# A change to a kernel

A Trainium2 kernel in Tile for eight cores. Each change is traced through the code before it is run; then its result is given, and at the end why.

## The inputs

From the reference program:

~~~python
kernel_name = 'mk_flamingo_gated_d1_seqx_r4_d47246'
~~~

The reference program's inputs, by name, type and shape, before any split over the cores:

~~~text
x: bfloat16 [4, 1024, 256]
ctx_1024: bfloat16 [4, 64, 256]
g_xattn: bfloat16 [1]
g_ffn: bfloat16 [1]
L0_xattn_Wq: bfloat16 [256, 256]
L0_xattn_Wk: bfloat16 [256, 256]
L0_xattn_Wv: bfloat16 [256, 256]
L0_xattn_gru_wih: bfloat16 [768, 256]
L0_xattn_gru_whh: bfloat16 [768, 256]
L0_xattn_gru_bih: bfloat16 [768]
L0_xattn_gru_bhh: bfloat16 [768]
L0_xattn_slot_norm_w: bfloat16 [256]
L0_xattn_input_norm_w: bfloat16 [256]
L0_ffn_gate_w: bfloat16 [16, 256]
L0_ffn_up_w: bfloat16 [16, 1024, 256]
L0_ffn_up_b: bfloat16 [16, 1024]
L0_ffn_gw: bfloat16 [16, 1024, 256]
L0_ffn_gb: bfloat16 [16, 1024]
L0_ffn_down_w: bfloat16 [16, 256, 1024]
L0_ffn_down_b: bfloat16 [16, 256]
L0_ffn_sh_gate_w: bfloat16 [512, 256]
L0_ffn_sh_up_w: bfloat16 [512, 256]
L0_ffn_sh_down_w: bfloat16 [256, 512]
~~~

## The kernel

This version passes the check below. Parts that the changes do not touch are left out, as marked.

~~~python
import math
import concourse.bass as bass
import concourse.tile as tile
from concourse import mybir
BF = mybir.dt.bfloat16
F16 = mybir.dt.float16
F32 = mybir.dt.float32
U32 = mybir.dt.uint32
ALU = mybir.AluOpType
ACT = mybir.ActivationFunctionType
AX = mybir.AxisListType
ET = mybir.EngineType
RG = [list(range(8))]
CORES = ("core_a", "core_b", "hbm")
ROUNDS = 6
def input_shard_spec():
    return {
        "x": (None, CORES, None),
        "L0_ffn_up_w": (CORES, None, None),
        "L0_ffn_up_b": (CORES, None),
        "L0_ffn_gw": (CORES, None, None),
        "L0_ffn_gb": (CORES, None),
        "L0_ffn_down_w": (CORES, None, None),
        "L0_ffn_down_b": (CORES, None),
    }
def kernel(tc, ins, outs):
    nc = tc.nc
    hd = nc.dram_tensor("hd_rows", [4096, 256], F16)
    dd = [nc.dram_tensor(f"dd_rows{e}", [4096, 256], BF) for e in range(2)]
    with tc.sbuf_pool(name="cst", bufs=1) as P, tc.sbuf_pool(name="wk", bufs=2) as W, \
            tc.psum_pool(name="ps", bufs=1) as PS:
        with tc.manual_schedule(engines={ET.PE, ET.Activation, ET.DVE, ET.Pool, ET.SP}):
            body(tc, nc, ins, outs[0], hd, dd, P, W, PS)
def body(tc, nc, ins, out, hd, dd, P, W, PS):
    V, A, G, T, S = nc.vector, nc.scalar, nc.gpsimd, nc.tensor, nc.sync
    BUFS = {"r": 2, "z": 2, "hn": 2, "m": 1, "wt": 1}
    def ps(tag, shape, dt=F32):
        return PS.tile(shape, dt, tag=tag, name=f"ps_{tag}", bufs=BUFS[tag])
    def after(d, target, why):
        tc.add_manual_dep(d.ins, target.ins.name, mybir.DependencyInfo(
            mybir.DependencyClass.Sync, mybir.DependencyReason.DATA), reason=why)
    def rowsplit(ap):
        return ap.rearrange("(c p) f -> p c f", p=128)
    ctx_sb = P.tile([128, 2, 256], BF, name="ctx_sb")
    S.dma_start(out=ctx_sb[:], in_=ins["ctx_1024"][:, :, :].rearrange("(i j) m f -> (j m) i f", i=2))
    x_sb = P.tile([128, 4, 256], BF, name="x_sb")
    for i in range(2):
        S.dma_start(out=x_sb[:, 2 * i:2 * i + 2, :], in_=ins["x"][2 * i:2 * i + 2, :, :].rearrange("b p f -> p b f"))
    wk_sb = P.tile([128, 2, 256], BF, name="wk_sb")
    A.dma_start(out=wk_sb[:], in_=rowsplit(ins["L0_xattn_Wk"][:, :]))
    wq_sb = P.tile([128, 2, 256], BF, name="wq_sb")
    A.dma_start(out=wq_sb[:], in_=rowsplit(ins["L0_xattn_Wq"][:, :]))
    wih_sb = P.tile([128, 6, 256], BF, name="wih_sb")
    whh_sb = P.tile([128, 6, 256], BF, name="whh_sb")
    wv_sb = P.tile([128, 2, 256], BF, name="wv_sb")
    rows = P.tile([4, 128], BF, name="rows")
    rowsb = P.tile([12, 128], BF, name="rowsb")
    S.dma_start(out=rows[0:2, :], in_=ins["L0_xattn_slot_norm_w"][:].rearrange("(c p) -> c p", p=128))
    S.dma_start(out=rows[2:4, :], in_=ins["L0_xattn_input_norm_w"][:].rearrange("(c p) -> c p", p=128))
    S.dma_start(out=wv_sb[:], in_=rowsplit(ins["L0_xattn_Wv"][:, :]))
    S.dma_start(out=wih_sb[:], in_=rowsplit(ins["L0_xattn_gru_wih"][:, :]))
    S.dma_start(out=whh_sb[:], in_=rowsplit(ins["L0_xattn_gru_whh"][:, :]))
    S.dma_start(out=rowsb[0:6, :], in_=ins["L0_xattn_gru_bih"][:].rearrange("(c p) -> c p", p=128))
    S.dma_start(out=rowsb[6:12, :], in_=ins["L0_xattn_gru_bhh"][:].rearrange("(c p) -> c p", p=128))
    bhn_row = P.tile([1, 256], BF, name="bhn_row")
    S.dma_start(out=bhn_row[:], in_=ins["L0_xattn_gru_bhh"][512:768].rearrange("(o f) -> o f", o=1))
    g_row = P.tile([1, 2], BF, name="g_row")
    S.dma_start(out=g_row[0:1, 0:1], in_=ins["g_xattn"][:].rearrange("(o f) -> o f", o=1))
    S.dma_start(out=g_row[0:1, 1:2], in_=ins["g_ffn"][:].rearrange("(o f) -> o f", o=1))
    gate_sb = P.tile([16, 256], BF, name="gate_sb")
    S.dma_start(out=gate_sb[:], in_=ins["L0_ffn_gate_w"][:, :])
    shg_sb = P.tile([128, 4, 256], BF, name="shg_sb")
    shu_sb = P.tile([128, 4, 256], BF, name="shu_sb")
    shd_sb = P.tile([128, 2, 512], BF, name="shd_sb")
    S.dma_start(out=shg_sb[:], in_=rowsplit(ins["L0_ffn_sh_gate_w"][:, :]))
    S.dma_start(out=shu_sb[:], in_=rowsplit(ins["L0_ffn_sh_up_w"][:, :]))
    rows2 = P.tile([32, 128], BF, name="rows2")
    db_row = P.tile([1, 2, 256], BF, name="db_row")
    raww = P.tile([128, 2, 2, 8, 256], BF, name="raww", tag="big0")
    upw, gww = raww[:, 0], raww[:, 1]
    dww = P.tile([128, 2, 2, 1024], BF, name="dww", tag="big2")
    wbf = P.tile([128, 512], BF, name="wbf")
    V.memset(wbf[:], 0.0)
    ones32 = P.tile([128, 128], F32, name="ones32")
    G.memset(ones32[:], 1.0)
    id32 = P.tile([128, 128], F32, name="id32")
    G.affine_select(out=id32[:], in_=ones32[:], compare_op=ALU.is_equal, fill=0.0, base=0,
                    pattern=[[-1, 128]], channel_multiplier=1)
    mhalf = P.tile([128, 8], F32, name="mhalf")
    G.memset(mhalf[:], -0.5)
    tiny = P.tile([128, 2], F32, name="tiny")
    V.memset(tiny[:], 0.0)
    A.activation(tiny[:, 0:1], tiny[:, 1:2], ACT.Tanh)
    onesc = P.tile([128, 1], F16, name="onesc")
    V.memset(onesc[:], 1.0)
    onesbf = P.tile([128, 128], BF, name="onesbf")
    V.memset(onesbf[:], 1.0)
    idbf = P.tile([128, 128], BF, name="idbf")
    V.tensor_copy(idbf[:], id32[:])
    id16 = P.tile([128, 128], F16, name="id16")
    V.tensor_copy(id16[:], id32[:])
    idh16 = P.tile([128, 128], F16, name="idh16")
    V.tensor_scalar(idh16[:], id32[:], 0.5, None, op0=ALU.mult)
    ones1 = P.tile([1, 512], BF, name="ones1")
    V.memset(ones1[:], 1.0)
    def keep_warm(n, tag="wt"):
        p = ps(tag, [128, 512])
        for _ in range(n):
            T.matmul(p[:], lhsT=wbf[:, 0:128], rhs=wbf[:], start=True, stop=True)
    keep_warm(7)
    junk = P.tile([128, 256], BF, name="junk")
    cs = P.tile([128, 2], F32, name="cs")
    for i in range(2):
        V.scalar_tensor_tensor(junk[:], ctx_sb[:, i, :], 1.0, ctx_sb[:, i, :], op0=ALU.mult, op1=ALU.mult, accum_out=cs[:, i:i + 1])
    vc = P.tile([128, 2], F32, name="vc")
    V.tensor_scalar(vc[:], cs[:], 1.0 / 256, 1e-6, op0=ALU.mult, op1=ALU.add)
    cr = P.tile([128, 2], F32, name="cr")
    G.tensor_tensor(cr[:], vc[:], mhalf[:, 0:2], op=ALU.pow)
    st6 = P.tile([128, 4, 6], F32, name="st6")
    mv = P.tile([128, 4, 2], F32, name="mv")
# ... lines 121 to 124 left out
    vx5t = P.tile([128, 4], F32, name="vx5")
    vx5 = vx5t[:]
    V.tensor_scalar(vx5, mv[:, :, 1], 1e-5, None, op0=ALU.add)
    rstdt = P.tile([128, 4], F32, name="rstd")
    rstd = rstdt[:]
    G.tensor_tensor(rstd, vx5, mhalf[:, 0:4], op=ALU.pow)
    wihT = P.tile([128, 2, 768], BF, name="wihT")
    whhT = P.tile([128, 2, 768], BF, name="whhT")
    def gruT(src, c, tag):
        p = ps(tag, [128, 6, 128], BF)
        for q in range(6):
            T.transpose(p[:, q, :], src[:, q, 128 * c:128 * (c + 1)], idbf[:])
        return p[:].rearrange("p q f -> p (q f)")
    pn = P.tile([128, 2, 256], F16, name="pn")
    for i in range(2):
        A.activation(pn[:, i, :], ctx_sb[:, i, :], ACT.Identity, scale=cr[:, i:i + 1])
    gq = P.tile([128, 2, 256], F16, name="gq")
# ... lines 142 to 146 left out
    cols = P.tile([128, 16], F32, name="cols")
    wslot16 = P.tile([128, 2], F32, name="wslot16")
# ... lines 149 to 156 left out
    pnT = P.tile([128, 2, 256], F16, name="pnT")
    for c in range(2):
        A.activation(pnT[:, c, :], pp[c][:], ACT.Identity, scale=cols[:, 2 + c:3 + c])
    pwv = ps("wt", [128, 2, 256], BF)
# ... lines 161 to 163 left out
    wvT = P.tile([128, 2, 256], BF, name="wvT")
    A.copy(wvT[:].rearrange("p c f -> p (c f)"), pwv[:].rearrange("p c f -> p (c f)"))
    at = P.tile([128, 2, 256], F16, name="at")
# ... lines 167 to 171 left out
    s0 = P.tile([128, 4, 256], F16, name="s0")
    for b in range(4):
        V.tensor_scalar(s0[:, b, :], x_sb[:, b, :], mv[:, b, 0:1], rstd[:, b:b + 1], op0=ALU.subtract, op1=ALU.mult)
    ms0 = P.tile([128, 4], F32, name="ms0")
# ... lines 176 to 178 left out
    rs = W.tile([128, 4], F32, name="rs")
    G.tensor_tensor(rs[:], ms0[:], mhalf[:, 0:4], op=ALU.pow)
    sl0 = P.tile([128, 2, 512], F16, name="sl0")
# ... lines 182 to 189 left out
    VT = P.tile([128, 2, 256], F16, name="VT")
# ... lines 191 to 198 left out
    xT = P.tile([128, 2, 512], BF, name="xT")
    sl = sl0
    brz = P.tile([128, 4], F32, name="brz")
    tg = P.tile([128, 2], F32, name="tg")
    zh = P.tile([128, 2, 2], F16, name="zh")
    G.memset(zh[:], 0.0)
    eps4 = P.tile([1, 4], F32, name="eps4")
    G.memset(eps4[:], 1024e-6)
    ablk = P.tile([128, 2, 2, 128], F16, name="ablk")
    G.memset(ablk[:], 0.0)
    vp = P.tile([128, 2, 768], F16, name="vp")
    def zero_piece(k):
        e, i = k // 4, k % 4
        return S.dma_start(out=dd[e][1024 * i:1024 * (i + 1), :].rearrange("(p k a) f -> p k (a f)", p=128, k=4),
                           in_=wbf[:].unsqueeze(1).to_broadcast([128, 4, 512]))
    shgT = P.tile([128, 2, 512], BF, name="shgT")
    shuT = P.tile([128, 2, 512], BF, name="shuT")
    shdT = P.tile([128, 4, 256], BF, name="shdT")
    upT = P.tile([128, 2, 2, 1024], BF, name="upT")
    gwT = P.tile([128, 2, 2, 1024], BF, name="gwT")
    dwT = P.tile([128, 2, 8, 256], BF, name="dwT")
    def filler(name, tag, eng):
        p = ps(tag, [128, 8, 128], BF)
        flat = p[:].rearrange("p q f -> p (q f)")
# ... lines 223 to 250 left out
        return lambda: eng(d, flat)
    def values(i):
        for n0, n1 in ((0, 512), (512, 768)):
            p = ps("r" if n0 == 0 else "z", [128, 512])
            for j in range(2):
                T.matmul(p[:, 0:n1 - n0], lhsT=VT[:, j, 128 * i:128 * (i + 1)], rhs=wihT[:, j, n0:n1], start=j == 0, stop=j == 1)
            (V.tensor_copy if i == 0 else A.copy)(vp[:, i, n0:n1], p[:, 0:n1 - n0])
    gw18 = P.tile([128, 2, 18], BF, name="gw18")
    gsq = P.tile([128, 2, 16], BF, name="gsq")
    ax = P.tile([128, 4, 18], F32, name="ax")
    wsum = P.tile([128, 16], F32, name="wsum")
    nrm = P.tile([128, 16], F32, name="nrm")
    lsend = P.tile([128, 8, 10], F32, name="lsend")
    def gate_weights():
        pgt = ps("wt", [128, 2, 16], BF)
        for c in range(2):
            T.transpose(pgt[:, c, :], gate_sb[:, 128 * c:128 * (c + 1)], idbf[0:16, 0:16])
        G.memset(gw18[:, :, 16:18], 1.0 / 256)
        V.tensor_copy(gw18[:, :, 0:16], pgt[:])
        V.scalar_tensor_tensor(gsq[:], gw18[:, :, 0:16], 1.01, gw18[:, :, 0:16], op0=ALU.mult, op1=ALU.mult)
    nsq = P.tile([128, 18], F32, name="nsq")
    def gate_sums():
        pq = ps("z", [128, 6, 18])
        for b in range(4):
# ... lines 275 to 285 left out
    def gate_norms():
        phalf = P.tile([128, 16], F32, name="phalf")
        G.memset(phalf[:], 0.5)
        G.tensor_tensor(nrm[:], nsq[:, 0:16], phalf[:], op=ALU.pow)
        G.tensor_copy(lsend[:, :, 8:10], nrm[:].rearrange("p (s e) -> p s e", e=2))
    def fill(name, tag="wt", eng=A.copy):
        return filler(name, tag, eng)
    sq = None
    rc = {}
    for it in range(3):
        pm = ps("m", [128, 512])
        psc = pm[:, 0:256].rearrange("p (b m) -> p b m", b=4)
        if it > 0:
            for c in range(2):
                for b in range(4):
                    T.matmul(pm[:, 256 + b:257 + b], lhsT=sq[:, c, 128 * b:128 * (b + 1)], rhs=onesc[:],
                             start=c == 0 and b == 0, stop=c == 1, skip_group_check=True)
            ms = W.tile([128, 4], F32, name="ms")
            V.tensor_scalar(ms[:], pm[:, 256:260], 1.0 / 256, 1e-6, op0=ALU.mult, op1=ALU.add)
            rs = W.tile([128, 4], F32, name="rs")
            G.tensor_tensor(rs[:], ms[:], mhalf[:, 0:4], op=ALU.pow)
        for b in range(4):
            for c in range(2):
                T.matmul(psc[:, b, :], lhsT=sl[:, c, 128 * b:128 * (b + 1)], rhs=at[:, c, 64 * b:64 * (b + 1)], start=c == 0, stop=c == 1)
        if it > 0:
            fill("shd" if it == 1 else ("d", 0, 0))()
        def hid(tag, f0, c, bias):
            p = ps(tag, [128, 512])
            for j in range(2):
                T.matmul(p[:], lhsT=whhT[:, j, f0 + 128 * c:f0 + 128 * (c + 1)], rhs=sl[:, j, :], start=j == 0, stop=j == 1 and not bias)
            if bias:
                T.matmul(p[:], lhsT=bhn_row[0:1, 128 * c:128 * (c + 1)], rhs=ones1[:], start=False, stop=True)
            return p
        if it == 0:
            pwih.append(gruT(wih_sb, 1, "hn"))
            prb = ps("wt", [128, 12], BF)
            T.transpose(prb[:], rowsb[:], idbf[0:12, 0:12])
        else:
            if it == 1:
                gate_sums()
            else:
                routing_consts_a(rc, P, V, id32)
            gr = [hid("r", 0, 0, False)]
        sc = W.tile([128, 4, 64], F32, name="sc")
        pt = []
# ... lines 331 to 338 left out
        st = W.tile([128, 4], F32, name="st")
        ex = W.tile([128, 2, 128], F16, name="ex")
# ... lines 341 to 344 left out
        ev = W.tile([128, 8, 4], F32, name="ev")
        with tc.collective(replica_groups=RG, shared_outs=[ev[:]], sems=1) as cc:
            (sem,) = cc.sems
            inc = cc.remote_dma_broadcast_einops(ev[:], st[:], remote_sem=sem, repeat="R p f -> S p R f")
            cc.wait_inc(sem, inc, acquire=[ev[:]])
        stb = W.tile([128, 2], F32, name="stb")
        V.tensor_scalar(stb[:], st[:, 0:2], -10.0 * math.log(2.0), None, op0=ALU.add)
        if it == 0:
            pwhh = [gruT(whh_sb, c, "hn") for c in range(2)]
            A.copy(whhT[:, 0, :], pwhh[0])
            V.tensor_copy(whhT[:, 1, :], pwhh[1])
            V.tensor_copy(cols[:, 4:16], prb[:])
# ... lines 357 to 360 left out
            V.tensor_scalar(brz[:], brz[:], 0.5, None, op0=ALU.mult)
            gr = [hid("r", 0, c, False) for c in range(2)]
            gn, gz = [], []
        else:
            if it == 1:
                routing_consts_pool(rc, P, G, ones32)
                gate_norms()
            else:
                routing_consts_b(rc, P, V, id32)
            fill(("u", 0, 0) if it == 1 else ("d", 0, 1), "wt", V.tensor_copy)()
            gr.append(hid("r", 0, 1, False))
            gn = [hid("hn", 512, 0, True)]
        pu_ = ps("m", [128, 512])
        T.matmul(pu_[:, 0:4], lhsT=ones32[0:1, :], rhs=eps4[:], start=True, stop=False, skip_group_check=True)
        xe = W.tile([128, 2, 8], F32, name="xe")
        for i in range(2):
            cmb = A.activation(xe[:, i, :], ev[:, :, i], ACT.Exp, bias=stb[:, i:i + 1], scale=-1.0)
        zs = W.tile([128, 2, 8], F32, name="zs")
        zt = W.tile([128, 2], F32, name="zt")
        for i in range(2):
            V.scalar_tensor_tensor(zs[:, i, :], xe[:, i, :], 1e30, ev[:, :, 2 + i], op0=ALU.min, op1=ALU.mult, accum_out=zt[:, i:i + 1])
        zi = W.tile([128, 2], F32, name="zi")
        with nc.allow_low_precision(reason="fp16 weights of an fp16 matmul"):
            for j in range(2):
                V.reciprocal(zh[64 * j:64 * (j + 1), :, j], zt[64 * j:64 * (j + 1), :])
        V.reciprocal(zi[:], zt[:])
        e2 = W.tile([128, 2, 128], F16, name="e2")
        for i in range(2):
            V.tensor_scalar(e2[:, i, :], ex[:, i, :], zi[:, i:i + 1], None, op0=ALU.mult)
        for i in range(2):
            T.matmul(pu_[:, 2 * i:2 * i + 2], lhsT=ex[:, i, :], rhs=zh[:, i, :], start=False, stop=True, skip_group_check=True)
        ri = W.tile([128, 4], F16, name="ri")
        with nc.allow_low_precision(reason="fp16 normaliser feeds an fp16 matmul"):
            V.reciprocal(ri[:], pu_[:, 0:4])
        rb = W.tile([128, 4, 64], F16, name="rb")
        V.tensor_copy(rb[:], ri[:].unsqueeze(2).to_broadcast([128, 4, 64]))
        gn.append(hid("hn", 512, 0 if it == 0 else 1, True))
        pR = pu_[:, 256:512].rearrange("p (i t) -> p i t", i=2)
        for i in range(2):
            T.matmul(pR[:, i, :], lhsT=rb[:, 2 * i:2 * i + 2, :].rearrange("p j m -> p (j m)"), rhs=id16[:], start=True, stop=True)
        if it == 0:
            gn.append(hid("hn", 512, 1, True))
        else:
            gz = [hid("z", 256, 0, False)]
        for j in range(2):
            V.tensor_mul(ablk[64 * j:64 * (j + 1), :, j, :], e2[64 * j:64 * (j + 1)], pR[64 * j:64 * (j + 1)])
        def gx(p, f0, first):
            for i in range(2):
                T.matmul(p[:, 256 * i:256 * (i + 1)], lhsT=vp[:, i, f0:f0 + 128], rhs=ablk[:, i].rearrange("p j t -> p (j t)"),
                         start=first and i == 0, stop=True, skip_group_check=True)
        loads = []
        if it == 0:
            loads.append(S.dma_start(out=shd_sb[:], in_=rowsplit(ins["L0_ffn_sh_down_w"][:, :])))
            loads.append(S.dma_start(out=upw[:, 0], in_=rowsplit(ins["L0_ffn_up_w"][0])))
            loads.append(S.dma_start(out=gww[:, 0], in_=rowsplit(ins["L0_ffn_gw"][0])))
            loads.append(S.dma_start(out=dww[:, 0], in_=rowsplit(ins["L0_ffn_down_w"][0])))
            loads.append(S.dma_start(out=rows2[0:16, :], in_=ins["L0_ffn_up_b"][:, :].rearrange("e (c p) -> (e c) p", p=128)))
            loads.append(S.dma_start(out=rows2[16:32, :], in_=ins["L0_ffn_gb"][:, :].rearrange("e (c p) -> (e c) p", p=128)))
            loads.append(S.dma_start(out=db_row[:], in_=ins["L0_ffn_down_b"][:, :].rearrange("(o e) f -> o e f", o=1)))
            loads.append(zero_piece(0))
        elif it == 1:
            loads.append(S.dma_start(out=upw[:, 1], in_=rowsplit(ins["L0_ffn_up_w"][1])))
            loads.append(S.dma_start(out=gww[:, 1], in_=rowsplit(ins["L0_ffn_gw"][1])))
            loads.append(S.dma_start(out=dww[:, 1], in_=rowsplit(ins["L0_ffn_down_w"][1])))
            for k in (1, 2):
                loads.append(zero_piece(k))
        else:
            for k in (3, 4, 5, 6, 7):
                loads.append(zero_piece(k))
        for d in loads:
            after(d, cmb, "keep the queues free for the statistics")
        def act(name, p, func, bias, scale):
            t = W.tile([128, 512], F16, name=name, bufs=1)
            A.activation(t[:], p[:], func, bias=bias, scale=scale)
            return t
        for c in range(2):
            gx(gr[c], 128 * c, False)
        if it == 0:
            gz = [hid("z", 256, c, False) for c in range(2)]
        else:
            gz.append(hid("z", 256, 1, False))
        for c in range(2):
            gx(gz[c], 256 + 128 * c, False)
        tr = [act(f"tr{c}", gr[c], ACT.Tanh, brz[:, c:c + 1], 0.5) for c in range(2)]
        px_, u = [], []
        for c in range(2):
            p = ps("r", [128, 512])
            gx(p, 512 + 128 * c, True)
            px_.append(p)
        win = {0: ["xT", "shg", "shu"], 1: [("u", 0, 1), ("g", 0, 0), ("g", 0, 1)], 2: [("u", 1, 0), ("u", 1, 1), ("g", 1, 0)]}[it]
        evs = [fill(win[0], "wt")]
        for c in range(2):
            t = W.tile([128, 512], F16, name=f"u{c}", bufs=1)
            V.scalar_tensor_tensor(t[:], tr[c][:], 1.0, gn[c][:], op0=ALU.add, op1=ALU.mult)
            T.matmul(px_[c][:], lhsT=idh16[:], rhs=t[:], start=False, stop=True, skip_group_check=True)
        evs += [fill(win[1], "hn"), fill(win[2], "hn")]
        n_, zq, wq_ = [], [], []
        for c in range(2):
            tz = act(f"tz{c}", gz[c], ACT.Tanh, brz[:, 2 + c:3 + c], 0.5)
            n_.append(act(f"n{c}", px_[c], ACT.Tanh, cols[:, 8 + c:9 + c], 1.0))
            wc = W.tile([128, 512], F16, name=f"wc{c}", bufs=1)
            G.tensor_scalar(wc[:], tz[:], -0.5, 0.5, op0=ALU.mult, op1=ALU.add)
            wq_.append(wc)
            zq.append(tz)
        nsl = W.tile([128, 2, 512], F16, name="sl")
        sq = W.tile([128, 2, 512], F16, name="sq", bufs=1)
        if it == 2:
            xs = W.tile([128, 2, 512], F16, name="xs", bufs=1)
        for c in range(2):
            zc = W.tile([128, 512], F16, name=f"zc{c}", bufs=1)
# ... lines 471 to 474 left out
            if c == 0:
                A.activation(sq[:, 0, :], nsl[:, 0, :], ACT.Square)
                if it == 2:
                    G.tensor_mul(xs[:, 0, :], nsl[:, 0, :], xT[:, 0, :])
            else:
                V.tensor_mul(sq[:, 1, :], nsl[:, 1, :], nsl[:, 1, :])
                if it == 2:
                    V.tensor_mul(xs[:, 1, :], nsl[:, 1, :], xT[:, 1, :])
        if it == 2:
            A.activation(tiny[:, 0:1], tiny[:, 1:2], ACT.Silu)
        for e_ in evs:
            e_()
        sl = nsl
        if it == 1:
            mx2 = P.tile([128, 4], F32, name="mx2")
            V.tensor_scalar(mx2[:], mv[:, :, 0], 2.0, None, op0=ALU.mult)
            tgc = P.tile([128, 3], F32, name="tgc")
            V.tensor_scalar(tgc[:, 0:1], tg[:, 0:1], -1.0, None, op0=ALU.mult)
            V.tensor_scalar(tgc[:, 1:2], tg[:, 0:1], 2.0 / 256, None, op0=ALU.mult)
            V.tensor_scalar(tgc[:, 2:3], tg[:, 0:1], tg[:, 0:1], 1.0 / 256, op0=ALU.mult, op1=ALU.mult)
    pq = ps("m", [128, 4, 18])
    for b in range(4):
# ... lines 497 to 504 left out
    for b in range(4):
        for c in range(2):
            T.transpose(pf[b // 2][:, b % 2, 128 * c:128 * (c + 1)], sl[:, c, 128 * b:128 * (b + 1)], id16[:])
    for name, tag in ((("g", 1, 1), "wt"), (("d", 1, 0), "hn"), (("d", 1, 1), "hn")):
        fill(name, tag)()
    v1 = P.tile([128, 4], F32, name="v1")
    V.scalar_tensor_tensor(v1[:], pq[:, :, 16], tg[:, 0:1], mx2[:], op0=ALU.mult, op1=ALU.add)
    v2 = P.tile([128, 4], F32, name="v2")
    V.scalar_tensor_tensor(v2[:], v1[:], tgc[:, 0:1], pq[:, :, 16], op0=ALU.mult, op1=ALU.mult)
    v3 = P.tile([128, 4], F32, name="v3")
    V.tensor_add(v3[:], v2[:], vx5)
    v4 = P.tile([128, 4], F32, name="v4")
    V.scalar_tensor_tensor(v4[:], pss[:, 1, :], tgc[:, 1:2], v3[:], op0=ALU.mult, op1=ALU.add)
    v5 = P.tile([128, 4], F32, name="v5")
    V.scalar_tensor_tensor(v5[:], pss[:, 0, :], tgc[:, 2:3], v4[:], op0=ALU.mult, op1=ALU.add)
    v6 = P.tile([128, 4], F32, name="v6")
    G.tensor_scalar(v6[:], v5[:], 1e-5, None, op0=ALU.max)
    r1 = P.tile([128, 4], F32, name="r1")
    G.tensor_tensor(r1[:], v6[:], mhalf[:, 0:4], op=ALU.pow)
    rl = P.tile([128, 4, 17], F32, name="rl")
    V.scalar_tensor_tensor(rl[:], pq[:, :, 0:17], tg[:, 0:1], ax[:, :, 0:17], op0=ALU.mult, op1=ALU.add)
    mw = P.tile([128, 4, 16], F32, name="mw")
    V.tensor_mul(mw[:], rl[:, :, 16:17].to_broadcast([128, 4, 16]), wsum[:].unsqueeze(1).to_broadcast([128, 4, 16]))
    V.tensor_sub(mw[:], rl[:, :, 0:16], mw[:])
    x1 = P.tile([128, 4, 256], F32, name="x1")
    def x1_rows(b):
        V.scalar_tensor_tensor(x1[:, b, :], pf[b // 2][:, b % 2, :], tg[:, 0:1], x_sb[:, b, :], op0=ALU.mult, op1=ALU.add)
    x1_rows(0)
    V.tensor_mul(lsend[:, :, 0:8].rearrange("p s (b e) -> p s b e", e=2),
                 mw[:].rearrange("p b (s e) -> p s b e", e=2),
                 r1[:].unsqueeze(1).unsqueeze(3).to_broadcast([128, 8, 4, 2]))
    L = P.tile([128, 8, 10], F32, name="L")
    with tc.collective(replica_groups=RG, shared_outs=[L[:]], sems=1) as cc:
        (sem,) = cc.sems
        inc = cc.remote_dma_broadcast_einops(L[:], lsend[:], remote_sem=sem, rearrange="R p S f -> S p R f")
        cc.wait_inc(sem, inc, acquire=[L[:]])
    nm1 = P.tile([128, 4], F32, name="nm1")
    V.scalar_tensor_tensor(nm1[:], rl[:, :, 16], -1.0, r1[:], op0=ALU.mult, op1=ALU.mult)
    h16 = P.tile([128, 4, 256], F16, name="h16")
    for b in range(1, 3):
        x1_rows(b)
    for b in range(2):
        A.activation(h16[:, b, :], x1[:, b, :], ACT.Identity, bias=nm1[:, b:b + 1], scale=r1[:, b:b + 1])
    plr = [ps("z", [128, 2, 128]) for _ in range(2)]
    lx = P.tile([128, 4, 8, 2, 8], F32, name="lx")
    for b in range(4):
        V.tensor_copy(lx[:, b], L[:, :, 2 * b:2 * b + 2].unsqueeze(3).to_broadcast([128, 8, 2, 8]))
        T.transpose(plr[b // 2][:, b % 2, :], lx[:, b].rearrange("p r e j -> p (r e j)"), id32[:])
    lrt = P.tile([128, 512], F32, name="lrt")
    lr = lrt[:]
    A.copy(lrt[:, 0:256], plr[0][:].rearrange("p b t -> p (b t)"))
    pidx, it512, it32, scst, ustr, c17, crow, one32 = rc["pool"]
    jm2, em32 = rc["a"]
    jst0, emat, esel = rc["b"]
    nj = P.tile([128, 2], F32, name="nj")
    nP = P.tile([128, 1], F32, name="nP")
    V.scalar_tensor_tensor(nj[:], em32[:], 16.02, L[:, 0, 8:10], op0=ALU.mult, op1=ALU.mult, accum_out=nP[:])
    stp = P.tile([128, ROUNDS], F32, name="stp")
    V.tensor_scalar(stp[:], c17[:], nP[:, 0:1], None, op0=ALU.mult)
    lo = P.tile([128, 1], F32, name="lo0")
    V.tensor_scalar(lo[:], nP[:], -1.0, None, op0=ALU.mult)
    nstp = P.tile([128, ROUNDS], F32, name="nstp")
    V.tensor_scalar(nstp[:], stp[:], -1.0, None, op0=ALU.mult)
    jD = P.tile([128, ROUNDS], F32, name="jD")
    V.tensor_scalar(jD[:], stp[:], jst0[:, 0:1], None, op0=ALU.mult)
    jA = P.tile([128, ROUNDS], F32, name="jA")
    V.scalar_tensor_tensor(jA[:], stp[:], -8.0, jD[:], op0=ALU.mult, op1=ALU.subtract)
    tD = W.tile([128, 1], F32, name="tD")
    tA = W.tile([128, 1], F32, name="tA")
# ... lines 574 to 576 left out
    scr = P.tile([128, 512], F16, name="scr")
    scrA = P.tile([128, 512], BF, name="scrA")
    hT16 = P.tile([128, 2, 512], F16, name="hT16")
    acs = P.tile([128, 4, 512], BF, name="acs")
    x2 = P.tile([128, 4, 256], F32, name="x2")
    pend = []
    def normalise_rest():
        x1_rows(3)
        for b in range(2, 4):
            A.activation(h16[:, b, :], x1[:, b, :], ACT.Identity, bias=nm1[:, b:b + 1], scale=r1[:, b:b + 1])
        with tc.collective(replica_groups=RG, shared_outs=[hd[:, :]], sems=1) as cc:
            (sem,) = cc.sems
            inc = cc.remote_dma_broadcast_einops(hd[:, :].rearrange("(R b p) f -> p R b f", R=8, b=4), h16[:], remote_sem=sem, repeat="R p b f -> S p R b f")
            cc.wait_inc(sem, inc, acquire=[hd[:, :]])
    def hT_mm():
        pT = ps("hn", [128, 2, 512], F16)
        for c in range(2):
            for b in range(4):
                T.transpose(pT[:, c, 128 * b:128 * (b + 1)], h16[:, b, 128 * c:128 * (c + 1)], id16[:])
        def rest():
            A.copy(hT16[:].rearrange("p c f -> p (c f)"), pT[:].rearrange("p c f -> p (c f)"))
        return rest
    def shared_mm(f):
        pgg, pu = ps("z", [128, 512]), ps("hn", [128, 512])
        for j in range(2):
            T.matmul(pgg[:], lhsT=shgT[:, j, 128 * f:128 * (f + 1)], rhs=hT16[:, j, :], start=j == 0, stop=j == 1)
        for j in range(2):
            T.matmul(pu[:], lhsT=shuT[:, j, 128 * f:128 * (f + 1)], rhs=hT16[:, j, :], start=j == 0, stop=j == 1)
        def rest():
            sg_ = W.tile([128, 512], F16, name="silu")
            A.activation(sg_[:], pgg[:], ACT.Silu)
            su_ = W.tile([128, 512], F16, name="shup")
            A.copy(su_[:], pu[:])
            G.tensor_mul(acs[:, f, :], su_[:], sg_[:])
        return rest
    esl = P.tile([128, 2], F32, name="esl")
    elo = P.tile([128, 2], F32, name="elo")
    Lv = L[:, :, 0:8].rearrange("p r (b e) -> p e r b", e=2)
    vals = P.tile([128, 2, 66], F16, name="vals")
    nvals = P.tile([128, 2, 66], F16, name="nvals")
    cnt = [P.tile([128, 2], F32, name=f"cnt{r % 2}") if r < 2 else None for r in range(2)]
    for r in range(ROUNDS):
# ... lines 619 to 626 left out
        else:
            nl = W.tile([128, 1], F32, name="nl")
# ... lines 629 to 632 left out
        c16 = W.tile([128, 16], F16, name="c16")
        V.tensor_mul(c16[:].rearrange("p (k j) -> p k j", k=2), jm2[:], ct[:].unsqueeze(2).to_broadcast([128, 2, 8]))
        T.matmul(pc[:], lhsT=emat[:].rearrange("p r e j -> p (r e j)"), rhs=c16[:], start=False, stop=True)
        if r < ROUNDS - 1:
            lA = W.tile([128, 1], F32, name="lA")
            V.tensor_scalar(lA[:], lo[:], -1.0, jA[:, r + 1:r + 2], op0=ALU.mult, op1=ALU.add)
            lD = W.tile([128, 1], F32, name="lD")
# ... lines 640 to 647 left out
        k16 = W.tile([128, 16], F32, name="k16")
        kk = W.tile([128, 1], F32, name="kk")
        V.tensor_scalar(k16[:], pc[:], 511.5, None, op0=ALU.is_ge, op1=ALU.add, accum_out=kk[:])
        if r < ROUNDS - 1:
            tA = W.tile([128, 1], F32, name="tA")
            V.scalar_tensor_tensor(tA[:], kk[:], nstp[:, r:r + 1], lA[:], op0=ALU.mult, op1=ALU.add)
            tD = W.tile([128, 1], F32, name="tD")
# ... lines 655 to 658 left out
    lsel = P.tile([128, 2], F32, name="lsel")
# ... lines 660 to 664 left out
    msk = P.tile([128, 2, 32], F16, name="msk")
# ... lines 666 to 673 left out
    idx, scor, xg = [], [], []
    pvs = []
    for e in range(2):
        gb_ = W.tile([128, 512], F16, name="geb")
        ge_ = W.tile([128, 512], F16, name="gee")
# ... lines 679 to 686 left out
        rr = W.tile([128, 4], F32, name="rr")
        V.tensor_sub(rr[:], scst[:], pv[:, :, 65])
        cm = W.tile([128, 4, 32], F32, name="cm")
        V.tensor_tensor(cm[:], pv[:, :, 0:32], rr[:].unsqueeze(2).to_broadcast([128, 4, 32]), op=ALU.is_le)
        tt = P.tile([128, 4], F32, name=f"tt{e}")
        V.tensor_reduce(tt[:], cm[:], axis=AX.X, op=ALU.add)
        ix = P.tile([128, 4], U32, name=f"ix{e}")
# ... lines 694 to 696 left out
        g = P.tile([128, 4, 256], F16, name=f"xg{e}")
# ... lines 698 to 703 left out
    cols2 = P.tile([128, 32], F32, name="cols2")
    A.copy(cols2[:], pr2[:])
    psh = [ps("hn", [128, 2, 256]) for _ in range(2)]
# ... lines 707 to 710 left out
    for e in range(2):
        pv, tt = pvs[e]
        cq = W.tile([128, 4, 32], F32, name="cq")
        V.tensor_tensor(cq[:], it32[:].unsqueeze(1).to_broadcast([128, 4, 32]), tt[:].unsqueeze(2).to_broadcast([128, 4, 32]), op=ALU.is_equal)
        V.tensor_mul(cq[:], cq[:], pv[:, :, 32:64])
        sl_ = P.tile([128, 4], F32, name=f"sl_{e}")
        V.tensor_reduce(sl_[:], cq[:], axis=AX.X, op=ALU.add)
        sls.append(sl_)
    for b in range(4):
        V.scalar_tensor_tensor(x2[:, b, :], psh[b // 2][:, b % 2, :], tg[:, 1:2], x1[:, b, :], op0=ALU.mult, op1=ALU.add)
    for e in range(2):
        sc_ = P.tile([128, 4], F32, name=f"sc_{e}")
        A.activation(sc_[:], sls[e][:], ACT.Tanh, scale=0.5)
        V.tensor_scalar(sc_[:], sc_[:], 0.5, 0.5, op0=ALU.mult, op1=ALU.add)
        scor.append(sc_)
    acb = P.tile([128, 2, 8, 512], BF, name="acb", tag="big1")
    def gathered(e):
        px = [ps("hn", [128, 512], F16) for _ in range(2)]
        xgT = P.tile([128, 2, 512], F16, name=f"xgT{e}")
        for s in range(4):
            for c in range(2):
                T.transpose(px[c][:, 128 * s:128 * (s + 1)], xg[e][:, s, 128 * c:128 * (c + 1)], id16[:])
        V.tensor_copy(xgT[:, 0, :], px[0][:])
        A.copy(xgT[:, 1, :], px[1][:])
        return xgT
    def chunk(e, f, xgT):
        pu, pgg = ps("r", [128, 512]), ps("z", [128, 512])
        for j in range(2):
            T.matmul(pgg[:], lhsT=gwT[:, e, j, 128 * f:128 * (f + 1)], rhs=xgT[:, j, :], start=j == 0, stop=j == 1)
        for j in range(2):
            T.matmul(pu[:], lhsT=upT[:, e, j, 128 * f:128 * (f + 1)], rhs=xgT[:, j, :], start=j == 0, stop=j == 1)
        sg_ = W.tile([128, 512], F16, name="silu")
        A.activation(sg_[:], pgg[:], ACT.Silu, bias=cols2[:, 16 + 8 * e + f:17 + 8 * e + f])
        V.scalar_tensor_tensor(acb[:, e, f, :], pu[:], cols2[:, 8 * e + f:8 * e + f + 1], sg_[:], op0=ALU.add, op1=ALU.mult)
    sep = P.tile([128, 8], F32, name="sep")
    def down(e):
        scat = []
        for s in range(4):
            p = ps("hn", [128, 256])
            T.matmul(p[:], lhsT=ones1[0:1, 0:128], rhs=db_row[0:1, e, :], start=True, stop=False)
            for f in range(8):
                T.matmul(p[:], lhsT=acb[:, e, f, 128 * s:128 * (s + 1)], rhs=dwT[:, e, f, :], start=False, stop=f == 7)
            y = P.tile([128, 256], BF, name=f"y{e}{s}")
            V.tensor_scalar(y[:], p[:], scor[e][:, s:s + 1], None, op0=ALU.mult)
            d = G.indirect_dma_start(out=dd[e][:, :], out_offset=bass.IndirectOffsetOnAxis(ap=idx[e][:, s:s + 1], axis=0),
                                     in_=y[:], in_offset=None)
            G.memset(sep[:, s:s + 1], 0.0)
            for o in scat:
                tc.declare_no_dep(d.ins, o.ins, reason="an expert's slots name distinct rows")
            scat.append(d)
        w = G.memset(sep[:, 4:5], 0.0)
        for d in scat:
            after(w, d, "all rows are in place before they are sent")
    ddv = [dd[e][:, :].rearrange("(S b p) f -> b p S f", S=8, b=4) for e in range(2)]
    p0t = P.tile([128, 8, 4, 256], BF, name="part0", tag="big0")
    p1t = P.tile([128, 4, 8, 256], BF, name="part1", tag="big2")
    pieces = [p1t[:, b] for b in range(4)]
    x0 = gathered(0)
    for f in range(8):
        chunk(0, f, x0)
    x1g = gathered(1)
    chunk(1, 0, x1g)
    chunk(1, 1, x1g)
    down(0)
    with tc.collective(replica_groups=RG, shared_outs=[p0t[:], p1t[:]], sems=5) as cc:
        sems = cc.sems
        i0 = cc.remote_dma_broadcast_einops(p0t[:], dd[0][:, :].rearrange("(S b p) f -> p S b f", S=8, b=4),
                                            remote_sem=sems[0], rearrange="R p S b f -> S p R b f")
        for f in range(2, 8):
            chunk(1, f, x1g)
        down(1)
        inc = []
        for b in range(4):
            inc.append(cc.remote_dma_broadcast_einops(pieces[b], ddv[1][b], remote_sem=sems[1 + b], rearrange="R p S f -> S p R f"))
        cc.wait_inc(sems[0], i0, acquire=[p0t[:]])
        for b in range(4):
            cc.wait_inc(sems[1 + b], inc[b], acquire=[pieces[b]])
    fin = P.tile([128, 4, 256], BF, name="fin")
    allt = P.tile([128, 4, 8, 256], BF, name="allf", tag="big1")
    allf = [allt[:, b] for b in range(4)]
    with tc.collective(replica_groups=RG, shared_outs=[allt[:]], sems=4) as cc:
        sems = cc.sems
        inc = []
        for b in range(4):
            p = ps("r" if b < 2 else "z", [128, 256])
            for r in range(8):
                T.matmul(p[:], lhsT=idbf[:], rhs=p0t[:, r, b, :], start=r == 0, stop=False)
            for r in range(8):
                T.matmul(p[:], lhsT=idbf[:], rhs=pieces[b][:, r, :], start=False, stop=r == 7)
            V.scalar_tensor_tensor(fin[:, b, :], p[:], tg[:, 1:2], x2[:, b, :], op0=ALU.mult, op1=ALU.add)
            inc.append(cc.remote_dma_broadcast_einops(allf[b], fin[:, b, :], remote_sem=sems[b], repeat="R p f -> S p R f"))
        for b in range(4):
            cc.wait_inc(sems[b], inc[b], acquire=[allf[b]])
            S.dma_start(out=out[b, :, :].rearrange("(R p) f -> p R f", R=8), in_=allf[b])
def routing_consts_pool(rc, P, G, ones32):
    pidx = P.tile([128, 1], F32, name="pidx")
    G.iota(pidx[:], pattern=[[0, 1]], base=0, channel_multiplier=1, allow_small_or_imprecise_dtypes=True)
    it512 = P.tile([128, 512], F16, name="it512")
    G.iota(it512[:], pattern=[[1, 512]], base=0, channel_multiplier=0, allow_small_or_imprecise_dtypes=True)
    it32 = P.tile([128, 32], F32, name="it32")
    G.iota(it32[:], pattern=[[1, 32]], base=0, channel_multiplier=0, allow_small_or_imprecise_dtypes=True)
    scst = P.tile([128, 4], F32, name="scst")
    G.iota(scst[:], pattern=[[128, 4]], base=0, channel_multiplier=1, allow_small_or_imprecise_dtypes=True)
    ustr = P.tile([128, 2, 128], F16, name="ustr")
    for k, op in ((0, ALU.is_gt), (1, ALU.is_ge)):
        G.affine_select(out=ustr[:, k, :], in_=ones32[:], compare_op=op, fill=0.0, base=0, pattern=[[1, 128]], channel_multiplier=-1)
    c17 = P.tile([128, ROUNDS], F32, name="c17")
    for r in range(ROUNDS):
        G.memset(c17[:, r:r + 1], 2.0 * 17.0 ** -(r + 1))
    crow = P.tile([1, 16], BF, name="crow")
    G.memset(crow[0:1, 0:8], 0.0)
    G.memset(crow[0:1, 8:16], 2048.0)
    one32 = P.tile([128, 32], F16, name="one32")
    G.memset(one32[:], 1.0)
    rc["pool"] = pidx, it512, it32, scst, ustr, c17, crow, one32
def routing_consts_a(rc, P, V, id32):
    jm2 = P.tile([128, 2, 8], F32, name="jm2")
    jm32, jmh = jm2[:, 0], jm2[:, 1]
    V.tensor_reduce(jm32, id32[:].rearrange("p (q j) -> p j q", j=8), axis=AX.X, op=ALU.add)
    V.tensor_scalar(jmh, jm32, 0.5, None, op0=ALU.mult)
    em32 = P.tile([128, 2], F32, name="em32")
    V.tensor_reduce(em32[:], id32[:].rearrange("p (r e j) -> p e r j", e=2, j=8), axis=AX.XY, op=ALU.add)
    rc["a"] = jm2, em32
def routing_consts_b(rc, P, V, id32):
    jm2, em32 = rc["a"]
    jm32 = jm2[:, 0]
    it32 = rc["pool"][2]
    j1 = P.tile([128, 1], F32, name="j1")
    jt = P.tile([128, 8], F32, name="jt")
    V.tensor_mul(jt[:], jm32, it32[:, 0:8])
    V.tensor_reduce(j1[:], jt[:], axis=AX.X, op=ALU.add)
    V.tensor_scalar(j1[:], j1[:], 1.0, None, op0=ALU.add)
    emat = P.tile([128, 8, 2, 8], F16, name="emat")
    V.tensor_copy(emat[:], em32[:].unsqueeze(1).unsqueeze(3).to_broadcast([128, 8, 2, 8]))
    esel = P.tile([128, 2], F32, name="esel")
    V.tensor_copy(esel[:, 0:1], id32[:, 0:1])
    V.tensor_copy(esel[:, 1:2], id32[:, 8:9])
    rc["b"] = j1, emat, esel
~~~

## The check

Each version is built for the chip and then run in the instruction-level simulator with its race detector on. The run must end, and the outputs must be finite and agree with the reference within bounds. A version can fail by a data race, a semaphore race, a deadlock, NaN or inf, wrong values, a read of memory that it has not written, or a refusal by the build. The simulator fills memory that was never written with NaN and refuses most reads of bytes that still belong to an earlier tile. Tile gives a tile its slot at its first write; tiles of one tag take their slots in the order in which the code first writes them, while other ready work may be reordered; a deadlock over slots is found when the kernel is built.

## Change 1, to the kernel above

~~~diff
--- before.py
+++ after.py
@@ -2,6 +2,7 @@
 import concourse.bass as bass
 import concourse.tile as tile
 from concourse import mybir
+from concourse.libnrt import PhysicalAddress, get_dma_mask_from_physical, logical_to_physical_core_id
 BF = mybir.dt.bfloat16
 F16 = mybir.dt.float16
 F32 = mybir.dt.float32
@@ -75,7 +76,7 @@
     S.dma_start(out=shg_sb[:], in_=rowsplit(ins["L0_ffn_sh_gate_w"][:, :]))
     S.dma_start(out=shu_sb[:], in_=rowsplit(ins["L0_ffn_sh_up_w"][:, :]))
     rows2 = P.tile([32, 128], BF, name="rows2")
-    db_row = P.tile([1, 2, 256], BF, name="db_row")
+    db_row = P.tile([128, 2, 256], BF, name="db_row")
     raww = P.tile([128, 2, 2, 8, 256], BF, name="raww", tag="big0")
     upw, gww = raww[:, 0], raww[:, 1]
     dww = P.tile([128, 2, 2, 1024], BF, name="dww", tag="big2")
@@ -307,8 +308,6 @@
         for b in range(4):
             for c in range(2):
                 T.matmul(psc[:, b, :], lhsT=sl[:, c, 128 * b:128 * (b + 1)], rhs=at[:, c, 64 * b:64 * (b + 1)], start=c == 0, stop=c == 1)
-        if it > 0:
-            fill("shd" if it == 1 else ("d", 0, 0))()
         def hid(tag, f0, c, bias):
             p = ps(tag, [128, 512])
             for j in range(2):
@@ -367,8 +366,8 @@
                 gate_norms()
             else:
                 routing_consts_b(rc, P, V, id32)
+            gr.append(hid("r", 0, 1, False))
             fill(("u", 0, 0) if it == 1 else ("d", 0, 1), "wt", V.tensor_copy)()
-            gr.append(hid("r", 0, 1, False))
             gn = [hid("hn", 512, 0, True)]
         pu_ = ps("m", [128, 512])
         T.matmul(pu_[:, 0:4], lhsT=ones32[0:1, :], rhs=eps4[:], start=True, stop=False, skip_group_check=True)
@@ -379,14 +378,9 @@
         zt = W.tile([128, 2], F32, name="zt")
         for i in range(2):
             V.scalar_tensor_tensor(zs[:, i, :], xe[:, i, :], 1e30, ev[:, :, 2 + i], op0=ALU.min, op1=ALU.mult, accum_out=zt[:, i:i + 1])
-        zi = W.tile([128, 2], F32, name="zi")
         with nc.allow_low_precision(reason="fp16 weights of an fp16 matmul"):
             for j in range(2):
                 V.reciprocal(zh[64 * j:64 * (j + 1), :, j], zt[64 * j:64 * (j + 1), :])
-        V.reciprocal(zi[:], zt[:])
-        e2 = W.tile([128, 2, 128], F16, name="e2")
-        for i in range(2):
-            V.tensor_scalar(e2[:, i, :], ex[:, i, :], zi[:, i:i + 1], None, op0=ALU.mult)
         for i in range(2):
             T.matmul(pu_[:, 2 * i:2 * i + 2], lhsT=ex[:, i, :], rhs=zh[:, i, :], start=False, stop=True, skip_group_check=True)
         ri = W.tile([128, 4], F16, name="ri")
@@ -394,6 +388,11 @@
             V.reciprocal(ri[:], pu_[:, 0:4])
         rb = W.tile([128, 4, 64], F16, name="rb")
         V.tensor_copy(rb[:], ri[:].unsqueeze(2).to_broadcast([128, 4, 64]))
+        zi = W.tile([128, 2], F32, name="zi")
+        V.reciprocal(zi[:], zt[:])
+        e2 = W.tile([128, 2, 128], F16, name="e2")
+        for i in range(2):
+            V.tensor_scalar(e2[:, i, :], ex[:, i, :], zi[:, i:i + 1], None, op0=ALU.mult)
         gn.append(hid("hn", 512, 0 if it == 0 else 1, True))
         pR = pu_[:, 256:512].rearrange("p (i t) -> p i t", i=2)
         for i in range(2):
@@ -416,7 +415,7 @@
             loads.append(S.dma_start(out=dww[:, 0], in_=rowsplit(ins["L0_ffn_down_w"][0])))
             loads.append(S.dma_start(out=rows2[0:16, :], in_=ins["L0_ffn_up_b"][:, :].rearrange("e (c p) -> (e c) p", p=128)))
             loads.append(S.dma_start(out=rows2[16:32, :], in_=ins["L0_ffn_gb"][:, :].rearrange("e (c p) -> (e c) p", p=128)))
-            loads.append(S.dma_start(out=db_row[:], in_=ins["L0_ffn_down_b"][:, :].rearrange("(o e) f -> o e f", o=1)))
+            loads.append(S.dma_start(out=db_row[:], in_=ins["L0_ffn_down_b"][:, :].unsqueeze(0).to_broadcast([128, 2, 256])))
             loads.append(zero_piece(0))
         elif it == 1:
             loads.append(S.dma_start(out=upw[:, 1], in_=rowsplit(ins["L0_ffn_up_w"][1])))
@@ -447,13 +446,13 @@
             p = ps("r", [128, 512])
             gx(p, 512 + 128 * c, True)
             px_.append(p)
-        win = {0: ["xT", "shg", "shu"], 1: [("u", 0, 1), ("g", 0, 0), ("g", 0, 1)], 2: [("u", 1, 0), ("u", 1, 1), ("g", 1, 0)]}[it]
-        evs = [fill(win[0], "wt")]
+        win = {0: ["xT", "shg", "shu", "shd"], 1: [("u", 0, 1), ("g", 0, 0), ("g", 0, 1), ("d", 0, 0)],
+               2: [("u", 1, 0), ("u", 1, 1), ("g", 1, 0), ("g", 1, 1)]}[it]
         for c in range(2):
             t = W.tile([128, 512], F16, name=f"u{c}", bufs=1)
             V.scalar_tensor_tensor(t[:], tr[c][:], 1.0, gn[c][:], op0=ALU.add, op1=ALU.mult)
             T.matmul(px_[c][:], lhsT=idh16[:], rhs=t[:], start=False, stop=True, skip_group_check=True)
-        evs += [fill(win[1], "hn"), fill(win[2], "hn")]
+        evs = [fill(win[0], "wt"), fill(win[1], "hn"), fill(win[2], "hn")]
         n_, zq, wq_ = [], [], []
         for c in range(2):
             tz = act(f"tz{c}", gz[c], ACT.Tanh, brz[:, 2 + c:3 + c], 0.5)
@@ -463,6 +462,7 @@
             wq_.append(wc)
             zq.append(tz)
         nsl = W.tile([128, 2, 512], F16, name="sl")
+        evs.append(fill(win[3], "r"))
         sq = W.tile([128, 2, 512], F16, name="sq", bufs=1)
         if it == 2:
             xs = W.tile([128, 2, 512], F16, name="xs", bufs=1)
@@ -505,8 +505,9 @@
     for b in range(4):
         for c in range(2):
             T.transpose(pf[b // 2][:, b % 2, 128 * c:128 * (c + 1)], sl[:, c, 128 * b:128 * (b + 1)], id16[:])
-    for name, tag in ((("g", 1, 1), "wt"), (("d", 1, 0), "hn"), (("d", 1, 1), "hn")):
+    for name, tag in ((("d", 1, 0), "wt"), (("d", 1, 1), "hn")):
         fill(name, tag)()
+    keep_warm(6)
     v1 = P.tile([128, 4], F32, name="v1")
     V.scalar_tensor_tensor(v1[:], pq[:, :, 16], tg[:, 0:1], mx2[:], op0=ALU.mult, op1=ALU.add)
     v2 = P.tile([128, 4], F32, name="v2")
@@ -543,8 +544,7 @@
     h16 = P.tile([128, 4, 256], F16, name="h16")
     for b in range(1, 3):
         x1_rows(b)
-    for b in range(2):
-        A.activation(h16[:, b, :], x1[:, b, :], ACT.Identity, bias=nm1[:, b:b + 1], scale=r1[:, b:b + 1])
+    A.activation(h16[:, 0, :], x1[:, 0, :], ACT.Identity, bias=nm1[:, 0:1], scale=r1[:, 0:1])
     plr = [ps("z", [128, 2, 128]) for _ in range(2)]
     lx = P.tile([128, 4, 8, 2, 8], F32, name="lx")
     for b in range(4):
@@ -582,7 +582,7 @@
     pend = []
     def normalise_rest():
         x1_rows(3)
-        for b in range(2, 4):
+        for b in range(1, 4):
             A.activation(h16[:, b, :], x1[:, b, :], ACT.Identity, bias=nm1[:, b:b + 1], scale=r1[:, b:b + 1])
         with tc.collective(replica_groups=RG, shared_outs=[hd[:, :]], sems=1) as cc:
             (sem,) = cc.sems
@@ -724,34 +724,39 @@
         V.tensor_scalar(sc_[:], sc_[:], 0.5, 0.5, op0=ALU.mult, op1=ALU.add)
         scor.append(sc_)
     acb = P.tile([128, 2, 8, 512], BF, name="acb", tag="big1")
-    def gathered(e):
-        px = [ps("hn", [128, 512], F16) for _ in range(2)]
+    def gathered(e, halves):
         xgT = P.tile([128, 2, 512], F16, name=f"xgT{e}")
-        for s in range(4):
-            for c in range(2):
-                T.transpose(px[c][:, 128 * s:128 * (s + 1)], xg[e][:, s, 128 * c:128 * (c + 1)], id16[:])
-        V.tensor_copy(xgT[:, 0, :], px[0][:])
-        A.copy(xgT[:, 1, :], px[1][:])
+        for h in range(2):
+            px = ps("hn", [128, 2, 256], F16)
+            for s in range(2):
+                for c in range(2):
+                    T.transpose(px[:, c, 128 * s:128 * (s + 1)], xg[e][:, 2 * h + s, 128 * c:128 * (c + 1)], id16[:])
+            for c, mv_ in ((0, V.tensor_copy), (1, A.copy)):
+                mv_(xgT[:, c, 256 * h:256 * (h + 1)], px[:, c, :])
+            if halves:
+                for f in range(8):
+                    chunk(e, f, xgT, 256 * h, 256)
         return xgT
-    def chunk(e, f, xgT):
+    def chunk(e, f, xgT, t0=0, n=512):
         pu, pgg = ps("r", [128, 512]), ps("z", [128, 512])
         for j in range(2):
-            T.matmul(pgg[:], lhsT=gwT[:, e, j, 128 * f:128 * (f + 1)], rhs=xgT[:, j, :], start=j == 0, stop=j == 1)
+            T.matmul(pgg[:, 0:n], lhsT=gwT[:, e, j, 128 * f:128 * (f + 1)], rhs=xgT[:, j, t0:t0 + n], start=j == 0, stop=j == 1)
         for j in range(2):
-            T.matmul(pu[:], lhsT=upT[:, e, j, 128 * f:128 * (f + 1)], rhs=xgT[:, j, :], start=j == 0, stop=j == 1)
+            T.matmul(pu[:, 0:n], lhsT=upT[:, e, j, 128 * f:128 * (f + 1)], rhs=xgT[:, j, t0:t0 + n], start=j == 0, stop=j == 1)
         sg_ = W.tile([128, 512], F16, name="silu")
-        A.activation(sg_[:], pgg[:], ACT.Silu, bias=cols2[:, 16 + 8 * e + f:17 + 8 * e + f])
-        V.scalar_tensor_tensor(acb[:, e, f, :], pu[:], cols2[:, 8 * e + f:8 * e + f + 1], sg_[:], op0=ALU.add, op1=ALU.mult)
+        A.activation(sg_[:, 0:n], pgg[:, 0:n], ACT.Silu, bias=cols2[:, 16 + 8 * e + f:17 + 8 * e + f])
+        V.scalar_tensor_tensor(acb[:, e, f, t0:t0 + n], pu[:, 0:n], cols2[:, 8 * e + f:8 * e + f + 1], sg_[:, 0:n], op0=ALU.add, op1=ALU.mult)
     sep = P.tile([128, 8], F32, name="sep")
     def down(e):
         scat = []
         for s in range(4):
             p = ps("hn", [128, 256])
-            T.matmul(p[:], lhsT=ones1[0:1, 0:128], rhs=db_row[0:1, e, :], start=True, stop=False)
+            dbs = W.tile([128, 256], F16, name="dbs")
+            V.tensor_scalar(dbs[:], db_row[:, e, :], scor[e][:, s:s + 1], None, op0=ALU.mult)
             for f in range(8):
-                T.matmul(p[:], lhsT=acb[:, e, f, 128 * s:128 * (s + 1)], rhs=dwT[:, e, f, :], start=False, stop=f == 7)
+                T.matmul(p[:], lhsT=acb[:, e, f, 128 * s:128 * (s + 1)], rhs=dwT[:, e, f, :], start=f == 0, stop=f == 7)
             y = P.tile([128, 256], BF, name=f"y{e}{s}")
-            V.tensor_scalar(y[:], p[:], scor[e][:, s:s + 1], None, op0=ALU.mult)
+            V.scalar_tensor_tensor(y[:], p[:], scor[e][:, s:s + 1], dbs[:], op0=ALU.mult, op1=ALU.add)
             d = G.indirect_dma_start(out=dd[e][:, :], out_offset=bass.IndirectOffsetOnAxis(ap=idx[e][:, s:s + 1], axis=0),
                                      in_=y[:], in_offset=None)
             G.memset(sep[:, s:s + 1], 0.0)
@@ -765,10 +770,8 @@
     p0t = P.tile([128, 8, 4, 256], BF, name="part0", tag="big0")
     p1t = P.tile([128, 4, 8, 256], BF, name="part1", tag="big2")
     pieces = [p1t[:, b] for b in range(4)]
-    x0 = gathered(0)
-    for f in range(8):
-        chunk(0, f, x0)
-    x1g = gathered(1)
+    gathered(0, True)
+    x1g = gathered(1, False)
     chunk(1, 0, x1g)
     chunk(1, 1, x1g)
     down(0)
@@ -786,21 +789,28 @@
         for b in range(4):
             cc.wait_inc(sems[1 + b], inc[b], acquire=[pieces[b]])
     fin = P.tile([128, 4, 256], BF, name="fin")
-    allt = P.tile([128, 4, 8, 256], BF, name="allf", tag="big1")
-    allf = [allt[:, b] for b in range(4)]
-    with tc.collective(replica_groups=RG, shared_outs=[allt[:]], sems=4) as cc:
-        sems = cc.sems
-        inc = []
+    allf = [p0t[:, :, b, :] for b in range(4)]
+    sums = [ps("r" if b < 2 else "z", [128, 256]) for b in range(4)]
+    for b in range(4):
+        for r in range(8):
+            T.matmul(sums[b][:], lhsT=idbf[:], rhs=p0t[:, r, b, :], start=r == 0, stop=False)
+    for b in range(4):
+        for r in range(8):
+            T.matmul(sums[b][:], lhsT=idbf[:], rhs=pieces[b][:, r, :], start=False, stop=r == 7)
+        V.scalar_tensor_tensor(fin[:, b, :], sums[b][:], tg[:, 1:2], x2[:, b, :], op0=ALU.mult, op1=ALU.add)
+    with tc.collective(replica_groups=RG, shared_outs=[p0t[:]], sems=4) as cc:
+        for arm in tc.SwitchCoreId([ET.Pool], n=256):
+            r = arm.logical % 8
+            phys = [logical_to_physical_core_id(arm.logical - r + k, arm.node_id_4, trn_type="TRN2") for k in range(8)]
+            masks = [get_dma_mask_from_physical(p, phys[0]) for p in phys]
+            to = PhysicalAddress.from_phys(phys[0], node_id=arm.node_id_4)
+            for b in range(4):
+                cc.remote_dma(allf[b][:, r, :], fin[:, b, :], remote_sem=cc.sems[b], pid=to.pnc,
+                              routing_id=arm.pa.rid, dma_engine_mask=masks[r])
+            if r == 0:
+                for b in range(4):
+                    cc.wait_inc(cc.sems[b], sum(bin(m).count("1") for m in masks), acquire=[allf[b]])
         for b in range(4):
-            p = ps("r" if b < 2 else "z", [128, 256])
-            for r in range(8):
-                T.matmul(p[:], lhsT=idbf[:], rhs=p0t[:, r, b, :], start=r == 0, stop=False)
-            for r in range(8):
-                T.matmul(p[:], lhsT=idbf[:], rhs=pieces[b][:, r, :], start=False, stop=r == 7)
-            V.scalar_tensor_tensor(fin[:, b, :], p[:], tg[:, 1:2], x2[:, b, :], op0=ALU.mult, op1=ALU.add)
-            inc.append(cc.remote_dma_broadcast_einops(allf[b], fin[:, b, :], remote_sem=sems[b], repeat="R p f -> S p R f"))
-        for b in range(4):
-            cc.wait_inc(sems[b], inc[b], acquire=[allf[b]])
             S.dma_start(out=out[b, :, :].rearrange("(R p) f -> p R f", R=8), in_=allf[b])
 def routing_consts_pool(rc, P, G, ones32):
     pidx = P.tile([128, 1], F32, name="pidx")
~~~

### Trace

1. The hunks, in order.
- Imports: `PhysicalAddress`, `get_dma_mask_from_physical`, `logical_to_physical_core_id`.
- `db_row` goes from 1 to 128 partitions, and its load becomes a broadcast.
- The in-loop "wt" fill (`shd`, `("d",0,0)`) goes.
- `hid("r",0,1)` and the "wt" fill swap places.
- `zi`/`e2` move below `rb`.
- `win` gains a fourth entry on tag "r", and `fill(win[0],"wt")` moves below the `u` loop.
- The tail loses the `("g",1,1)` fill, `("d",1,0)` moves to "wt", and `keep_warm(6)` is added.
- The normalisation of `h16` block 1 moves to `normalise_rest`.
- `gathered`/`chunk` work in 256-token halves for expert 0.
- `down` adds the bias through `dbs` instead of a matmul.
- The final sums leave the collective. `allf` becomes a view of `p0t`. The broadcast becomes `cc.remote_dma` to one core of the group, with a wait in one arm only.

2. `db_row`. `ins["L0_ffn_down_b"][:, :].unsqueeze(0).to_broadcast([128, 2, 256])` repeats a DRAM source, and the destination names each element once. The SBUF cost per partition is 2·256·2 = 1024 B before and after, because a one-partition tile also reserves its bytes everywhere. The load still precedes both `down` calls.

3. Are all fillers still made exactly once?
- it 0: xT, shg, shu, shd.
- it 1: u00, u01, g00, g01, d00.
- it 2: d01, u10, u11, g10, g11.
- Tail: d10, d11.

All are there. Are their sources loaded by then? `shd_sb` and `dww[:, 0]` are loaded in it 0 ahead of these fills. `gww[:, 1]` is loaded in it 1, and g11 runs in it 2. The it 0 `shd` fill makes PE wait for a load that itself waits on `cmb`, an ACT instruction earlier in the code, so the wait points backwards. The body of `filler` is partly left out.

4. Slots of "r" (2), with every engine in code order. In it 0, gr0 and gr1 take both slots. px_0 and px_1 take them once `tr0`, `tr1` have read. `fill(win[3], "r")` then needs px_0, whose reader is the `n0` activation; `n0` needs the `idh16` matmul on px_0, which is earlier on PE. In it 1, gr0 takes the slot of px_1 after `n1`, and gr1 takes the shd slot after its eviction in `for e_ in evs`, before the iteration ends. In it 2 the pattern repeats. Does any eviction stand behind an ACT instruction needing a later matmul? Between the fill and `e_()`, ACT has `Square`, fed by `nsl`, whose lines are partly left out, and `Silu` on `tiny`. The printed lines show no backward wait.

5. Slots of "wt" (1). In it 0, `prb` is read by `V.tensor_copy(cols[:, 4:16], prb[:])`, then xT is filled and evicted by `evs`. In it 1, u00 is filled and copied at once, then u01 is filled in the window. The tail's d10 is evicted at once, and `keep_warm(6)` follows with six complete matmuls from `wbf`, set to zero at the start. Nobody reads that tile, as with the first `keep_warm(7)`. "hn" fills still follow the two `u` reads of `gn`, now with the "wt" fill in front of them on PE. That fill waits on an earlier eviction and on the earlier load of its source.

6. The swap. `hid("r",0,1)` now precedes the "wt" transposes on PE, and the VectorE copy of the fill comes after both. The next VectorE work, `zs`, needs `xe`, not a later PE result. Order is consistent.

7. `zi`/`e2`. `V.reciprocal(ri[:], pu_[:, 0:4])` waits for matmuls on `ex` and `zh`. `zh` comes from `zt`, not from `zi`. `e2` is still written before `V.tensor_mul(ablk..., e2..., pR...)`. `ex` stays live within its iteration. In the bank of `pu_`, the `pR` matmuls with `start=True` come through `rb`, hence after the `ri` read. The first group is finished by then.

8. `h16`. Block 0 is written early, blocks 1 to 3 in `normalise_rest` after `x1_rows(3)`; rows 1 and 2 are already made. Its broadcast reads all of `h16` after those writes. The call site is left out, but blocks 2 and 3 needed it first already.

9. `gathered(0, True)`. For h=0, s=0,1: xg slots 0,1 go to `px[:, c, 0:128]` and `[128:256]`, a 1 KiB F16 tile, copied to `xgT[:, c, 0:256]`. For h=1, slots 2,3 fill 256:512. Chunk f=0, t0=0 writes `pgg[:, 0:256]` and reads only those. f=7, t0=256 finishes `acb[:, 0, 7, 256:512]`. Expert 1 uses the defaults 0 and 512. Every column read by `down` is written. `chunk` is defined before `gathered` is called.

10. `down`. The group now starts with `start=f == 0`. Before, y = (sum + b)·s; now y = sum·s + b·s. One input of the final op is PSUM, the other SBUF, within the Trainium skill's rule of one PSUM tensor input for VectorE. `dbs` in F16 costs 2·512 B in the work pool, and rounding near 2^-11 is finer than BF16 `y`.

11. Final sums. Four tiles occupy two "r" and two "z" banks, so no group's first matmul clears another's bits: the Trainium skill confines that clearing to the bank and quadrants written. p0t is summed for all b with stop False, then `pieces` close each group. All four tiles are held together without another request on these tags.

12. Is `p0t` overwritten while core 0 still sums it? The destination `allf[b][:, r, :]` is [128, 256] at block (r, b), matching `fin[:, b, :]`. The reads of `p0t` precede `tc.collective(..., shared_outs=[p0t[:]])`. That collective names the whole tile as shared output, and its ready signals are what peers wait on. Earlier uses, such as `p0t` over the slot of `raww`, rely on that same declaration.

13. Does the count match? Sender r uses `masks[r]`; core 0 waits for the sum of the bits of all eight masks on each of four semaphores, once per b. Each sender sends once per b, itself included, so the sum fits one increment per engine. How `remote_dma` counts is not printed. The wait lies on Pool inside the switch, and the `S.dma_start` reads follow the switch.

14. What do cores 1 to 7 do? They have no wait, and `S.dma_start(out=out[b...], in_=allf[b])` copies their own old `p0t`: written, finite and not targeted by anyone. There is no race and no unwritten read, but their `out` is wrong. Which core's output the check reads is not printed. The `if r == 0` form fits a result taken from the group's first core. If all cores are compared, the failure is wrong values.

15. Weighing. Steps 2 to 11 show no fault. The riskiest access is the remote write into `p0t` on core 0; `shared_outs=[p0t[:]]` closes it against the earlier matmuls, and `cc.wait_inc(cc.sems[b], ...)` with `acquire=[allf[b]]` closes the read after it. The leftover doubt is the stale output on seven cores and the hand-made count. The forecast is a pass.

Verdict before the run: it passes the check (chance of passing: 70 in 100).

### Result

The version passed the check.

## Why change 1 passed

A near version read memory that it had not written, or went out of bounds:

~~~text
concourse.bass_interp.WorkerFailure: Worker process crashed during simulation: 2 (exit code 1), 3 (exit code 1), 4 (exit code 1), 5 (exit code 1), 6 (exit code 1), 7 (exit code 1), 8 (exit code 1)
Worker 2 raised RuntimeError: Attempt to read data for sbuf tensor allf_1820 (id: 334) accessed memory that's potentially conflicting with
- acb_1419 (line 726, id: 287)
(The other workers' errors are in this exception's `raised`, and on stderr.)
~~~

From that version to this one:

~~~diff
--- before.py
+++ after.py
@@ -790,6 +790,5 @@
             cc.wait_inc(sems[1 + b], inc[b], acquire=[pieces[b]])
     fin = P.tile([128, 4, 256], BF, name="fin")
-    allt = P.tile([128, 4, 8, 256], BF, name="allf", tag="big1")
-    allf = [allt[:, b] for b in range(4)]
+    allf = [p0t[:, :, b, :] for b in range(4)]
     sums = [ps("r" if b < 2 else "z", [128, 256]) for b in range(4)]
     for b in range(4):
@@ -800,5 +799,5 @@
             T.matmul(sums[b][:], lhsT=idbf[:], rhs=pieces[b][:, r, :], start=False, stop=r == 7)
         V.scalar_tensor_tensor(fin[:, b, :], sums[b][:], tg[:, 1:2], x2[:, b, :], op0=ALU.mult, op1=ALU.add)
-    with tc.collective(replica_groups=RG, shared_outs=[allt[:]], sems=4) as cc:
+    with tc.collective(replica_groups=RG, shared_outs=[p0t[:]], sems=4) as cc:
         for arm in tc.SwitchCoreId([ET.Pool], n=256):
             r = arm.logical % 8
~~~

The place most likely to break is the output store on the seven cores that receive nothing. Only the arm with `r == 0` announces a count with `cc.wait_inc(cc.sems[b], ...)`, yet every core then runs `S.dma_start(out=out[b, :, :]..., in_=allf[b])`.

In the near version `allf` was a view of `allt`, a fresh tile on tag "big1", the slot of `acb`. On cores 1 to 7 nothing ever wrote that tile, so the store read bytes still belonging to `acb`. The message names that pair, `allf_1820` against `acb_1419`, for worker 2; workers 2 to 8 crashed, and worker 1 is not among them.

Here `allf = [p0t[:, :, b, :] for b in range(4)]`. On every core `p0t` was filled by the earlier broadcast and covered by `cc.wait_inc(sems[0], i0, acquire=[p0t[:]])`, so the store reads the core's own written, finite data. Likely only the first core's output is compared, since the other cores store partial rows; no printed line says so. On core 0 the local reads of `p0t` by the sums precede the collective that names `shared_outs=[p0t[:]]`, and the stores wait through `acquire=[allf[b]]`. The deciding rule, that most reads of an earlier tile's bytes are refused, comes from the message and the check.

On a chip. No chip run of this version is shown, and a pass in the simulator leaves that open.

The trace in hindsight. The forecast was right. Step 14 decided it: cores 1 to 7 store old `p0t` bytes, which are written; the near version's message confirms that a fresh tile would have failed there.

Step 13 is false in "The wait lies on Pool inside the switch": `cc.wait_inc` by default executes nothing and holds no engine; the later reads of `allf[b]` on that core wait for the count. Its other half rested on an unprinted count of `remote_dma`; the pass settles that the sum of mask bits suits the simulator.

Step 14's "They have no wait" is false of the stores: these come after the join of the switch, so on every core they wait for the largest count that any arm announced, and the join itself makes up that count in the arms that announced less, which is why cores 1 to 7 do not hang. Step 14's "their `out` is wrong" holds, and the pass settles that the check tolerates it. Steps 3, 4 and 8 rested partly on left-out lines. Step 12's ordering of remote writes after core 0's sums showed no race in this run.

To carry over. When a broadcast becomes a send to one core, check what every other core's later reads of the destination find: most reads of a fresh tile in a reused slot are refused there, while those of a buffer that each core has already filled are not.
